# A change to a kernel

A Trainium2 kernel in Tile. Each change is traced through the code before it is run; then its result is given, and at the end why.

## The inputs

From the reference program:

~~~python
kernel_name = 'mk_seq_preln_d1_jaxref_r4_85541d'
_drawn_inputs = setup_inputs
def setup_inputs(seed: int=0):
    np.random.seed(seed)
    _w = jnp.asarray
    def _L0_attn_setup():
        import jax, jax.numpy as jnp
        import numpy as np
        B, T, D, H = (64, 128, 256, 256)
        key = jax.random.key(seed)
        k1, k2, k3 = jax.random.split(key, 3)
        scale = 0.02
        return {'x': jax.random.normal(k1, (B, T, D), dtype=jnp.float32), 'Wi': jax.random.normal(k2, (H, D), dtype=jnp.float32) * scale, 'bi': jnp.zeros((H,), dtype=jnp.float32), 'Wh': jax.random.normal(k3, (H, H), dtype=jnp.float32) * scale, 'bh': jnp.zeros((H,), dtype=jnp.float32)}
    _L0_attn_in = _L0_attn_setup()
    def _L0_ffn_setup():
        import jax, jax.numpy as jnp
        import numpy as np
        B, T, D = (4, 512, 256)
        H, DH, E, SEL = (8, 64, 5, 2)
        def _topk_mask(logits, k):
            _, idx = jax.lax.top_k(logits, k)
            return jnp.sum(jax.nn.one_hot(idx, logits.shape[-1], dtype=logits.dtype), axis=-2)
        key = jax.random.key(seed)
        ks = jax.random.split(key, 7)
        s = 0.02
        x = jax.random.normal(ks[0], (B, T, D), dtype=jnp.float32)
        Wq = jax.random.normal(ks[1], (D, H * DH), dtype=jnp.float32) * s
        Wk = jax.random.normal(ks[2], (D, H * DH), dtype=jnp.float32) * s
        Ws = jax.random.normal(ks[3], (D, H * E), dtype=jnp.float32) * s
        Wd = jax.random.normal(ks[4], (D, H * E), dtype=jnp.float32) * s
        Wv = jax.random.normal(ks[5], (E, D, DH), dtype=jnp.float32) * s
        Wo = jax.random.normal(ks[6], (E, DH, D), dtype=jnp.float32) * s
        return {'x': x, 'Wq': Wq, 'Wk': Wk, 'Ws': Ws, 'Wd': Wd, 'Wv': Wv, 'Wo': Wo}
    _L0_ffn_in = _L0_ffn_setup()
    _d = {'L0_attn_x': _L0_attn_in['x'], 'L0_attn_Wi': _L0_attn_in['Wi'], 'L0_attn_bi': _L0_attn_in['bi'], 'L0_attn_Wh': _L0_attn_in['Wh'], 'L0_attn_bh': _L0_attn_in['bh'], 'L0_ffn_Wq': _L0_ffn_in['Wq'], 'L0_ffn_Wk': _L0_ffn_in['Wk'], 'L0_ffn_Ws': _L0_ffn_in['Ws'], 'L0_ffn_Wd': _L0_ffn_in['Wd'], 'L0_ffn_Wv': _L0_ffn_in['Wv'], 'L0_ffn_Wo': _L0_ffn_in['Wo']}
    _x0 = _d['L0_attn_x']
    _d['L0_attn_x'] = jax.random.normal(jax.random.fold_in(jax.random.key(seed), 1), (2, 2048, 256), dtype=_x0.dtype)
    del _x0
    return _d
def setup_inputs(seed=0):
    import zlib
    import numpy as np
    out = dict(_drawn_inputs(seed))
    spreads = {'L0_attn_bi': (0.0, 0.1), 'L0_attn_bh': (0.0, 0.1)}
    factors = {'L0_ffn_Wq': 8.0,
     'L0_ffn_Wk': 8.0,
     'L0_ffn_Ws': 7.448,
     'L0_ffn_Wd': 5.795,
     'L0_ffn_Wv': 2.752,
     'L0_ffn_Wo': 2.773}
    for name, (base, spread) in spreads.items():
        noise = np.random.default_rng([zlib.crc32(name.encode()), seed]).standard_normal(out[name].shape)
        drawn = base * np.exp(spread * noise) if base else spread * noise
        out[name] = jnp.asarray(drawn.astype(out[name].dtype))
    for name, factor in factors.items():
        out[name] = (out[name] * factor).astype(out[name].dtype)
    return out
~~~

## The kernel

This version passes the check below. Parts that the changes do not touch are left out, as marked.

~~~python
from contextlib import ExitStack
import concourse.bass as bass
import concourse.tile as tile
from concourse import mybir
from concourse.masks import make_identity
from concourse._compat import with_exitstack
F32 = mybir.dt.float32
I32 = mybir.dt.int32
AF = mybir.ActivationFunctionType
ALU = mybir.AluOpType
AX = mybir.AxisListType
P = 128
EPS = 1e-5
PSUM = bass.MemoryType.PSUM
# ... lines 15 to 30 left out
):
    nc = tc.nc
    B, T, D = x.shape
    E, _, DH = Wv.shape
    H = Wq.shape[1] // DH
    KC = D // P
    NCH = T // P
    NP = H // 2
    QB = 512
    NQ = T // QB
    QS = QB // P
    ED = E * DH
    HE = H * E
    SCALE = float(DH) ** -0.5
    const = ctx.enter_context(tc.tile_pool(name="const", bufs=1))
    keep = ctx.enter_context(tc.tile_pool(name="keep", bufs=1))
    rw = ctx.enter_context(ExitStack())
    rconst = rw.enter_context(tc.tile_pool(name="rconst", bufs=1))
    xt = []
    for c in range(NCH):
        t = rconst.tile([P, B, D], F32, tag=f"x{c}", name=f"x{c}")
        xt.append(t)
    dram = ctx.enter_context(tc.tile_pool(name="dram", bufs=1, space=bass.MemoryType.DRAM))
    x1d = dram.tile([NCH, P, B, D], F32, name="x1d")
    xvd = dram.tile([B, NCH // 4, P, 4, DH, E], F32, name="xvd")
    def load_x(c):
        nc.sync.dma_start(
            out=xt[c], in_=x.rearrange("b (n s) d -> s n b d", s=NCH)[c]
        )
    load_x(0)
    wi = rconst.tile([P, KC, D], F32, name="wi")
    wh = rconst.tile([P, KC, D], F32, name="wh")
    bias = rconst.tile([P, 2, KC], F32, name="bias")
# ... lines 64 to 66 left out
    with nc.allow_non_contiguous_dma(reason="two columns of biases"):
        nc.scalar.dma_start(out=bias[:, 0, :], in_=bi.rearrange("(c p) -> p c", p=P))
        nc.scalar.dma_start(out=bias[:, 1, :], in_=bh.rearrange("(c p) -> p c", p=P))
    nc.vector.tensor_tensor(bsum, bias[:, 0, :], bias[:, 1, :], ALU.add)
    ident = const.tile([P, P], F32, name="ident")
    make_identity(nc, ident)
    for c in range(1, NCH):
        load_x(c)
    wsd = const.tile([P, KC, 2 * HE], F32, name="wsd")
    nc.scalar.dma_start(out=wsd[:, :, 0:HE], in_=Ws.rearrange("(c p) g -> p c g", p=P))
    nc.scalar.dma_start(out=wsd[:, :, HE:], in_=Wd.rearrange("(c p) g -> p c g", p=P))
    wq = const.tile([P, KC, H * DH], F32, name="wq")
    wk = const.tile([P, KC, H * DH], F32, name="wk")
    wv = const.tile([P, KC, E, DH], F32, name="wv")
    wo = const.tile([P, (ED + P - 1) // P, D], F32, name="wo")
    nc.sync.dma_start(out=wq, in_=Wq.rearrange("(c p) h -> p c h", p=P))
    nc.sync.dma_start(out=wk, in_=Wk.rearrange("(c p) h -> p c h", p=P))
    for kc in range(KC):
        nc.sync.dma_start(
            out=wv[:, kc], in_=Wv[:, kc * P : (kc + 1) * P, :].rearrange("e p k -> p e k")
        )
    wo_rows = Wo.rearrange("e k d -> (e k) d")
    o_chunks = [(i, min(P, ED - i)) for i in range(0, ED, P)]
    for i, (r0, n) in enumerate(o_chunks):
        nc.sync.dma_start(out=wo[0:n, i, :], in_=wo_rows[r0 : r0 + n, :])
    fold = const.tile([P, DH], F32, name="fold")
    nc.vector.tensor_tensor(fold, ident[:, 0:DH], ident[:, DH:P], ALU.add)
    ones32 = const.tile([P, 32], F32, name="ones32")
    nc.vector.memset(ones32, 1.0)
# ... lines 96 to 138 stand in the diff
    xi = rst.tile([P, KC, S, B, NS], F32, name="xi")
    hs = rst.tile([P, KC, S, B, NS], F32, name="hs")
    ends = rst.tile([P, KC, B, NS + 1], F32, name="ends")
# ... lines 142 to 155 stand in the diff
                    nc.tensor.transpose(
                        tp[:, kc, b, :], xn[:, b, kc * P : (kc + 1) * P], ident
# ... lines 158 to 163 stand in the diff
                    nc.tensor.matmul(
                        px.rearrange("p b n -> p (b n)"),
                        lhsT=wi[:, kc, mc * P : (mc + 1) * P],
                        rhs=xnT[:, kc].rearrange("p b n -> p (b n)"),
                        start=kc == 0,
                        stop=kc == KC - 1,
                    )
# ... lines 171 to 176 stand in the diff
    ) as ps_h, tc.tile_pool(name="ps_c", bufs=1, space=PSUM) as ps_c:
        def run(nm, from_zero, keep_states):
            prev = None if from_zero else (lambda kc, b: ends[:, kc, b, 0:NS])
            for s in range(S):
                dst = {}
                if keep_states:
                    h = hs[:, :, s]
                elif s == S - 1:
                    h = ends[:, :, :, 1:]
                else:
                    h = sp.tile([P, KC, B, NS], F32, tag="h", name=f"h{nm}_{s}")
                for b in range(B):
                    if prev is None:
                        for mc in range(KC):
                            nc.scalar.activation(h[:, mc, b, :], xi[:, mc, s, b, :], AF.Tanh)
                        continue
                    ph = [
                        ps_h.tile([P, NS], F32, tag=f"ph{b}_{mc}", name=f"ph{nm}_{s}_{b}_{mc}")
                        for mc in range(KC)
                    ]
                    pre = sp.tile([P, KC, NS], F32, tag=f"pre{b}", name=f"pre{nm}_{s}_{b}")
                    for mc in range(KC):
# ... lines 199 to 206 left out
                        nc.vector.tensor_tensor(
                            pre[:, mc, :], ph[mc], xi[:, mc, s, b, :], ALU.add
# ... lines 209 to 212 left out
        run("b", False, True)
        N = KC * B * NS
        off = sp.tile([P, KC, B, NS], F32, tag="off", bufs=1, name="off")
        nc.vector.tensor_tensor(off, hs[:, :, S - 1], ends[:, :, :, 1:], ALU.subtract)
        good = sp.tile([P, KC, B, NS], F32, tag="good", bufs=1, name="good")
        nc.vector.tensor_scalar(good, off, TOL, None, ALU.is_le)
        nc.vector.scalar_tensor_tensor(good, off, -TOL, good, ALU.is_ge, ALU.mult)
        count = sp.tile([P, 1], F32, tag="count", bufs=1, name="count")
        nc.vector.tensor_reduce(count, good.rearrange("p c b n -> p (c b n)"), AX.X, ALU.add)
        pc = ps_c.tile([1, 1], F32, tag="pc", name="pc")
        nc.tensor.matmul(pc, lhsT=count, rhs=ones, start=True, stop=True)
        again = sp.tile([1, 1], I32, tag="again", bufs=1, name="again")
        nc.vector.tensor_scalar(again, pc, float(P * N) - 0.5, None, ALU.is_lt)
        flag = nc.values_load(again[0:1, 0:1], min_val=0, max_val=1)
        with tc.If(flag > 0):
# ... lines 228 to 317 stand in the diff
    ps_s = att.enter_context(tc.tile_pool(name="ps_s", bufs=2, space=PSUM))
    ps_o = att.enter_context(tc.tile_pool(name="ps_o", bufs=2, space=PSUM))
    ps_m = att.enter_context(tc.tile_pool(name="ps_m", bufs=2, space=PSUM))
    def misc(shape, nm):
        return ps_m.tile(shape, F32, tag="m", name=nm)
    heads = [(b, h) for b in range(B) for h in range(H)]
    units = [(i, n) for i in range(len(heads)) for n in range(NQ)]
    NT = len(units) * U_T
    k_of, v_of, q_of, xq_of, y_of = {}, {}, {}, {}, {}
    ring, part_of, low_of, o_of, es_of = {}, {}, {}, {}, {}
    HC = NCH // 2
    R = 32
    def keys(i, part):
        b, h = heads[i]
        if part == 0:
# ... lines 333 to 339 stand in the diff
                nc.tensor.matmul(
                    pk[g * R : (g + 1) * R],
                    lhsT=wk[:, kc, d0 : d0 + R],
                    rhs=xc[:, kc, c0 // 2 : (c0 + HC) // 2, o, :],
                    start=kc == 0,
                    stop=kc == KC - 1,
                    tile_position=(0, g * R),
                )
        nc.scalar.copy(k_of[i][:, c0 // 2 : (c0 + HC) // 2, :], pk)
    def queries(i, part):
        b, h = heads[i]
        pq = misc([P, QB], f"pq{i}_{part}")
        for kc in range(KC):
            for g in range(4):
                n, d0 = 2 * part + g // 2, h * DH + g % 2 * R
# ... lines 355 to 361 stand in the diff
                )
        q = ap.tile([P, QB], F32, tag="q", name=f"q{i}_{part}")
        qs = ap.tile([P, QB], F32, tag="qs", name=f"qs{i}_{part}")
        nc.scalar.mul(q, pq, -SCALE)
        nc.sync.dma_start(out=qs[0:DH, :], in_=q[DH:P, :])
        nc.sync.dma_start(out=qs[DH:P, :], in_=q[0:DH, :])
        q_of[i, 2 * part] = (q, qs)
        q_of[i, 2 * part + 1] = (qs, q)
    def experts(b, c):
        if c % 4 == 0:
            xq_of["x", b] = ap.tile([P, 4, DH, E], F32, tag="xw", bufs=1, name=f"xw{b}_{c}")
        pv = misc([P, E, DH], f"pv{b}_{c}")
# ... lines 374 to 380 stand in the diff
            )
        nc.scalar.copy(xq_of["x", b][:, c % 4], pv.rearrange("p e k -> p k e"))
        if c % 4 == 3:
            nc.sync.dma_start(out=xvd[b, c // 4], in_=xq_of["x", b])
    def fetch(i, part):
        xq = ap.tile([P, 4, DH, E], F32, tag="xq", bufs=1, name=f"xq{i}_{part}")
        nc.sync.dma_start(out=xq, in_=xvd[heads[i][0], part])
        xq_of[i, part] = xq
    def mix(i, part):
# ... lines 390 to 398 stand in the diff
    def mix_sum(i, part):
        pr = xq_of.pop(("p", i, part))
        nc.vector.tensor_reduce(v_of[i][:, 4 * part : 4 * part + 4, :], pr, AX.X, ALU.add)
    def scores(t):
        i, n = units[t // HC]
        c = t % HC
        ss = ps_s.tile([P, 2, QB], F32, tag="s", name=f"s{t}")
        for g in range(4):
            for o in range(2):
                half = slice(o * DH, (o + 1) * DH)
                nc.tensor.matmul(
                    ss[g * R : (g + 1) * R, o, :],
                    lhsT=k_of[i][half, c, g * R : (g + 1) * R],
                    rhs=q_of[i, n][o][half, :],
                    start=True,
# ... lines 414 to 417 left out
    def stage(t, ss):
        u, c = t // HC, t % HC
        if c == 0:
            part_of[u] = ap.tile([P, HC], F32, tag="part", name=f"part{u}")
        p = ap.tile([P, 2, QB], F32, tag="p", bufs=RING, name=f"p{t}")
        nc.vector.tensor_scalar(
            p, ss, 1.0, None, ALU.mult, ALU.min, accum_out=part_of[u][:, c : c + 1]
        )
        ring[t] = p
        if c == HC - 1:
            one = ap.tile([P, 1], F32, tag="one", name=f"one{u}")
            nc.vector.tensor_reduce(one, part_of.pop(u), AX.X, ALU.min)
            part_of["one", u] = one
    def turn_low(u):
        pl = misc([P, P], f"pl{u}")
        nc.tensor.transpose(pl, part_of.pop(("one", u)).to_broadcast([P, P]), ident)
        part_of["pl", u] = pl
    def spread_low(u):
        low_of[u] = ap.tile([P, 1], F32, tag="low", name=f"low{u}")
        nc.vector.tensor_reduce(low_of[u], part_of.pop(("pl", u)), AX.X, ALU.min)
    def exponential(t):
        nc.scalar.activation(ring[t], ring[t], AF.Exp, scale=-1.0, bias=low_of[t // HC])
    def add_up(t):
# ... lines 441 to 443 left out
        if c == 1:
            es_of[u] = ap.tile([P, 2, QB], F32, tag="es", name=f"es{u}")
        nc.gpsimd.tensor_tensor(
            es_of[u], ring[t], ring[t - 1] if c == 1 else es_of[u], ALU.add
        )
    def products(t):
        u, c = t // HC, t % HC
        i, _ = units[u]
        if c == 0:
            o_of[u] = ps_o.tile([P, QB], F32, tag="o", name=f"o{u}")
# ... lines 454 to 463 left out
        ring.pop(t)
    def take(u):
        os = ap.tile([P, QB], F32, tag="os", bufs=1, name=f"os{u}")
        nc.scalar.copy(os, o_of.pop(u))
        o_of["s", u] = os
    def close(u):
        i, n = units[u]
        b, h = heads[i]
        os, es = o_of.pop(("s", u)), es_of.pop(u)
        pc = misc([P, QB], f"pc{u}")
        po = pc[:, 0 : QS * DH].rearrange("p (s k) -> p s k", k=DH)
        pd = pc[:, QS * DH : QS * (DH + R)]
        pt = pc[:, QS * (DH + R) :]
        pr = pt.rearrange("p (s r) -> p s r", r=R)[:, :, 0]
        for s in range(QS):
            nc.tensor.matmul(
                po[:, s, :], lhsT=os[:, s * P : (s + 1) * P], rhs=fold, start=True, stop=True
            )
        eq = es.rearrange("p o (s g r) -> p o g s r", g=4, r=R)
        for o in range(2):
            for g in range(4):
                nc.tensor.matmul(
                    pd[g * R : (g + 1) * R, :],
                    lhsT=ones32,
                    rhs=eq[:, o, g],
                    start=o == 0,
                    stop=o == 1,
                    tile_position=(0, g * R),
                )
        nc.vector.transpose(pt, pd)
        nc.vector.tensor_scalar(
# ... lines 495 to 501 stand in the diff
        )
        if h == 0:
            y_of[b, n] = ap.tile([P, QS, E, DH], F32, tag="y", bufs=NQ, name=f"y{b}_{n}")
        y = y_of[b, n]
        my = y if h == 0 else ap.tile([P, QS, E, DH], F32, tag="pro", bufs=1, name=f"pro{u}")
        nc.vector.tensor_tensor(
            my,
            po.unsqueeze(2).to_broadcast([P, QS, E, DH]),
            mr.unsqueeze(3).to_broadcast([P, QS, E, DH]),
            ALU.mult,
        )
        o_of["p", u] = (y, my)
    def gather(u):
# ... lines 515 to 520 stand in the diff
        py = misc([P, len(o_chunks), P], f"py{b}_{c}")
        for k, (r0, m) in enumerate(o_chunks):
            nc.tensor.transpose(py[0:m, k, :], yf[:, r0 : r0 + m], ident)
        yT = ap.tile([P, len(o_chunks), P], F32, tag="yT", bufs=1, name=f"yT{b}_{c}")
        full = sum(m == P for _, m in o_chunks)
        nc.scalar.copy(yT[:, 0:full, :], py[:, 0:full, :])
        for k, (r0, m) in enumerate(o_chunks):
            if m < P:
                nc.scalar.copy(yT[0:m, k, :], py[0:m, k, :])
        z = ap.tile([P, D], F32, tag="z", name=f"z{b}_{c}")
        nc.sync.dma_start(out=z, in_=x1d[c, :, b, :])
        yT_of[b, c] = (yT, z)
    def project_out(b, c):
        yT, z = yT_of.pop((b, c))
        pz = misc([P, D], f"pz{b}_{c}")
        for k, (r0, m) in enumerate(o_chunks):
# ... lines 537 to 539 left out
                rhs=wo[0:m, k, :],
                start=k == 0,
                stop=k == len(o_chunks) - 1,
            )
        nc.vector.tensor_tensor(z, pz, z, ALU.add)
        nc.sync.dma_start(out=out[b].rearrange("(n s) d -> s n d", s=NCH)[c], in_=z)
    first, before, behind = {}, {}, {}
    def at(table, T, f, *a):
        table.setdefault(T, []).append(lambda: f(*a))
    H_T = NQ * U_T
    for i, (b, h) in enumerate(heads):
        T0 = i * H_T
        if i > 0:
            at(before, T0 - 2 * U_T + 1, keys, i, 0)
# ... lines 554 to 568 stand in the diff
        at(first, T1, turn_low, u)
        at(before, T1, spread_low, u)
        at(before, T1 + LAG, take, u)
        at(before, T1 + LAG + 1, close, u)
        at(behind, T1 + LAG + 2, gather, u)
        if h == H - 1:
            for s in range(QS):
                at(behind, T1 + LAG + 3 + s, turn_out, b, n * QS + s)
                at(before, T1 + LAG + 4 + s, project_out, b, n * QS + s)
    with tc.manual_schedule():
# ... lines 579 to 586 stand in the diff
            old = [t for t in (2 * (T - LAG), 2 * (T - LAG) + 1) if 0 <= t < 2 * NT]
            for t in exp:
                exponential(t)
                add_up(t)
            for t in new:
                ss = scores(t)
                stage(t, ss)
            for t in old:
                products(t)
            for f in first.pop(T, []):
                f()
            for f in before.pop(T, []):
                f()
# ... lines 600 to 613 stand in the diff
    gd = dram.tile([P, NCH, B, 2 * HE], F32, name="gd")
    with tc.If(flag > 0):
        with tc.tile_pool(name="rows", bufs=1) as rows, tc.tile_pool(
            name="row2", bufs=2
# ... lines 618 to 625 stand in the diff
                    wqk = rows.tile([P, 2, KC, DH], F32, tag="wqk", name=f"wqk{b}")
                    gv = rows.tile([P, NCH, E], F32, tag="gv", name=f"gv{b}")
                    gm = rows.tile([P, NCH, E], F32, tag="gm", name=f"gm{b}")
                    for j, W in enumerate((Wq, Wk)):
                        nc.sync.dma_start(
                            out=wqk[:, j],
                            in_=W.rearrange("(c p) h -> p c h", p=P)[:, :, bass.ds(h * DH, DH)],
                        )
                    with nc.allow_non_contiguous_dma(reason="gates of one head"):
                        nc.sync.dma_start(out=gv, in_=gd[:, :, b, bass.ds(h * E, E)])
                        nc.sync.dma_start(out=gm, in_=gd[:, :, b, bass.ds(h * E + HE, E)])
                    va = rows.tile([P, NCH, DH], F32, tag="va", name=f"va{b}")
                    for part in range(4):
                        xa = rows.tile([P, 4, DH, E], F32, tag="xa", name=f"xa{b}_{part}")
                        nc.sync.dma_start(out=xa, in_=xvd[b, part])
                        pa = rows.tile([P, 4, DH, E], F32, tag="pa", name=f"pa{b}_{part}")
                        w = gv[:, 4 * part : 4 * part + 4, :]
                        nc.vector.tensor_tensor(
                            pa, xa, w.unsqueeze(2).to_broadcast([P, 4, DH, E]), ALU.mult
                        )
                        nc.vector.tensor_reduce(
                            va[:, 4 * part : 4 * part + 4, :], pa, AX.X, ALU.add
                        )
                    qk = rows.tile([DH, 2, NQ * QB], F32, tag="qk", name=f"qk{b}")
                    for j, f in enumerate((SCALE, 1.0)):
                        for n in range(NQ):
                            pj = ps_b.tile([DH, QB], F32, tag="pj", name=f"pj{b}_{j}_{n}")
                            for kc in range(KC):
# ... lines 654 to 660 stand in the diff
                            nc.scalar.mul(qk[:, j, n * QB : (n + 1) * QB], pj, f)
                    for c in range(NCH):
                        sa = ps_a.tile([P, NQ * QB], F32, tag="sa", name=f"sa{b}_{c}")
                        for n in range(NQ):
                            nc.tensor.matmul(
                                sa[:, n * QB : (n + 1) * QB],
                                lhsT=qk[:, 0, c * P : (c + 1) * P],
                                rhs=qk[:, 1, n * QB : (n + 1) * QB],
                                start=True,
                                stop=True,
                            )
                        ma = row2.tile([P, 1], F32, tag="ma", name=f"ma{b}_{c}")
                        nc.vector.tensor_reduce(ma, sa, AX.X, ALU.max)
                        na = row2.tile([P, 1], F32, tag="na", name=f"na{b}_{c}")
                        nc.vector.tensor_scalar(na, ma, -1.0, None, ALU.mult)
                        ea = row2.tile([P, NQ * QB], F32, tag="ea", name=f"ea{b}_{c}")
                        nc.scalar.activation(ea, sa, AF.Exp, bias=na)
                        da = row2.tile([P, 1], F32, tag="da", name=f"da{b}_{c}")
                        nc.vector.tensor_reduce(da, ea, AX.X, ALU.add)
                        oa = ps_a.tile([P, DH], F32, tag="oa", name=f"oa{b}_{c}")
                        for j in range(NCH):
                            pt = ps_b.tile([P, P], F32, tag="pj", name=f"pt{b}_{c}_{j}")
                            nc.tensor.transpose(pt, ea[:, j * P : (j + 1) * P], ident)
                            eT = row2.tile([P, P], F32, tag="eT", name=f"eT{b}_{c}_{j}")
                            nc.scalar.copy(eT, pt)
                            nc.tensor.matmul(
# ... lines 687 to 690 left out
                                stop=j == NCH - 1,
# ... lines 692 to 694 left out
                        mra = row2.tile([P, E], F32, tag="mra", name=f"mra{b}_{c}")
                        nc.vector.tensor_scalar(mra, gm[:, c, :], ra, None, ALU.mult)
                        pra = row2.tile([P, E, DH], F32, tag="pra", name=f"pra{b}_{c}")
                        nc.vector.tensor_tensor(
                            pra,
                            oa.unsqueeze(1).to_broadcast([P, E, DH]),
                            mra.unsqueeze(2).to_broadcast([P, E, DH]),
                            ALU.mult,
                        )
                        nc.vector.tensor_tensor(ya[:, c], ya[:, c], pra, ALU.add)
                for c in range(NCH):
# ... lines 706 to 708 left out
                    za = row2.tile([P, D], F32, tag="za", name=f"za{b}_{c}")
                    nc.sync.dma_start(out=za, in_=x1d[c, :, b, :])
                    for k, (r0, m) in enumerate(o_chunks):
                        nc.tensor.transpose(pya[0:m, k, :], yf[:, r0 : r0 + m], ident)
                        nc.scalar.copy(yTa[0:m, k, :], pya[0:m, k, :])
                    pza = ps_a.tile([P, D], F32, tag="oa", name=f"pza{b}_{c}")
                    for k, (r0, m) in enumerate(o_chunks):
# ... lines 716 to 722 left out
                    nc.vector.tensor_tensor(za, pza, za, ALU.add)
                    nc.sync.dma_start(out=out[b].rearrange("(n s) d -> s n d", s=NCH)[c], in_=za)
# ... lines 725 to 736 left out
):
# ... lines 738 to 740 left out
    ins = {
        "x": L0_attn_x,
        "WiT": np.asarray(L0_attn_Wi).T,
        "bi": L0_attn_bi,
        "WhT": np.asarray(L0_attn_Wh).T,
# ... lines 746 to 766 left out
~~~

## The check

Each version is built for the chip and then run in the instruction-level simulator with its race detector on. The run must end, and the outputs must be finite and agree with the reference within bounds. A version can fail by a data race, a semaphore race, a deadlock, NaN or inf, wrong values, a read of memory that it has not written, or a refusal by the build. The simulator fills memory that was never written with NaN and refuses most reads of bytes that still belong to an earlier tile. Tile gives a tile its slot at its first write; tiles of one tag take their slots in the order in which the code first writes them, while other ready work may be reordered; a deadlock over slots is found when the kernel is built. The race detector takes semaphore waits and drains, with what follows from them, as order. Queue order serves between TensorE's matmuls and transposes, except in the row-tile case below; on another engine it does not order a compute instruction's write after an earlier compute instruction's read, whatever the distance. It also counts as data races, when nothing orders them, two engines on one PSUM bank and 32-partition quadrant, reads included; two matmuls from different row tiles of one tiling mode into one bank and quadrant; and two Pool instructions in which different Q7 cores both read or both write the same 16 partitions, the cores being counted from each operand's start partition. A wait on an engine's compute instruction covers its earlier compute instructions. Most reads of SBUF or PSUM bytes last written under another tensor's name are refused, padding included.

## Change 1, to the kernel above

~~~diff
--- before.py
+++ after.py
@@ -96,43 +96,36 @@
     unit = const.tile([P, 1], F32, name="unit")
     nc.vector.memset(unit, 1.0)
     den_low = const.tile([P, B * H * NQ], F32, name="den_low")
-    lower = const.tile([P, E, E], F32, name="lower")
-    nc.vector.memset(lower, 0.0)
-    for e in range(1, E):
-        nc.vector.memset(lower[:, e, 0:e], 1.0)
-    xn2T = keep.tile([P, KC, B, T], F32, name="xn2T")
-    gates_all = keep.tile([P, NCH, B, 2 * HE], F32, name="gates_all")
-    gates = [gates_all[:, c] for c in range(NCH)]
-    def layer_norm(pool, dst, src, nm):
-        st = pool.tile([P, B, 6], F32, tag="ln_st", name=f"st{nm}")
-        mv = pool.tile([P, B, 2], F32, tag="ln_mv", name=f"mv{nm}")
-        for b in range(B):
-            nc.vector.bn_stats(st[:, b, :], src[:, b, :])
-            nc.vector.bn_aggr(mv[:, b, :], st[:, b, :])
-        v = pool.tile([P, B], F32, tag="ln_v", name=f"v{nm}")
-        nc.vector.tensor_scalar(v, mv[:, :, 1], EPS, None, ALU.add)
-        half = pool.tile([P, B], I32, tag="ln_i", name=f"i{nm}")
-        nc.vector.tensor_scalar(half, v.bitcast(I32), 1, None, ALU.logical_shift_right)
-        y = pool.tile([P, B], I32, tag="ln_y", name=f"y{nm}")
-        nc.vector.tensor_scalar(y, half, -1.0, float(0x5F3759DF), ALU.mult, ALU.add)
-        y = y.bitcast(F32)
-        for n in range(4):
-            a = pool.tile([P, B], F32, tag="ln_a", name=f"a{nm}_{n}")
+    xT_of = [keep.tile([P, KC, T], F32, name=f"xT{b}") for b in range(B)]
+    gates_of = [keep.tile([P, NCH, 2 * HE], F32, name=f"gates{b}") for b in range(B)]
+    gl_of = {}
+    def new_logits(b, k):
+        gl_of[b, k] = keep.tile([P, NCH // 2, 2 * HE], F32, tag=f"gl{k}", name=f"gl{b}_{k}")
+    def stats(dst, src):
+        nc.vector.bn_stats(dst[0], src)
+        nc.vector.bn_aggr(dst[1], dst[0])
+    def roots(pool, var, n, nm):
+        got = {}
+        def begin():
+            v = pool.tile([P, n], F32, tag="rt_v", name=f"v{nm}")
+            nc.vector.tensor_scalar(v, var, EPS, None, ALU.add)
+            half = pool.tile([P, n], I32, tag="rt_i", name=f"i{nm}")
+            nc.vector.tensor_scalar(half, v.bitcast(I32), 1, None, ALU.logical_shift_right)
+            y = pool.tile([P, n], I32, tag="rt_y", name=f"y{nm}")
+            nc.vector.tensor_scalar(y, half, -1.0, float(0x5F3759DF), ALU.mult, ALU.add)
+            got["v"], got["y"] = v, y.bitcast(F32)
+        def better(k):
+            v, y = got["v"], got["y"]
+            a = pool.tile([P, n], F32, tag="rt_a", name=f"a{nm}_{k}")
             nc.vector.scalar_tensor_tensor(a, y, -0.5, y, ALU.mult, ALU.mult)
-            h = pool.tile([P, B], F32, tag="ln_h", name=f"h{nm}_{n}")
+            h = pool.tile([P, n], F32, tag="rt_h", name=f"h{nm}_{k}")
             nc.vector.tensor_tensor(h, a, v, ALU.mult)
-            z = pool.tile([P, B], F32, tag="ln_z", name=f"z{nm}_{n}")
+            z = pool.tile([P, n], F32, tag="rt_z" if k < 3 else "rt_r", name=f"z{nm}_{k}")
             nc.vector.scalar_tensor_tensor(z, h, 1.5, y, ALU.add, ALU.mult)
-            y = z
-        for b in range(B):
-            nc.vector.tensor_scalar(
-                dst[:, b, :],
-                src[:, b, :],
-                mv[:, b, 0:1],
-                y[:, b : b + 1],
-                ALU.subtract,
-                ALU.mult,
-            )
+            got["y"] = z
+        return got, [begin] + [lambda k=k: better(k) for k in range(4)]
+    def offset(dst, mean, root):
+        nc.vector.scalar_tensor_tensor(dst, mean, -1.0, root, ALU.mult, ALU.mult)
     S = NCH
     NS = P
     rst = rw.enter_context(tc.tile_pool(name="rst", bufs=1))
@@ -142,14 +135,52 @@
     ones = rst.tile([P, 1], F32, name="ones")
     nc.vector.memset(ends, 0.0)
     nc.vector.memset(ones, 1.0)
+    GRP = 4
     with tc.tile_pool(name="prep", bufs=2) as pp, tc.tile_pool(
-        name="lna", bufs=3
+        name="lna", bufs=2
     ) as lnp, tc.tile_pool(name="ps_xi", bufs=4, space=PSUM) as ps_xi, tc.tile_pool(
-        name="ps_t", bufs=2, space=PSUM
-    ) as ps_t:
-        for c in range(NCH):
-            xn = pp.tile([P, B, D], F32, tag="xn", name=f"xn{c}")
-            layer_norm(lnp, xn, xt[c], f"a{c}")
+        name="ps_t", bufs=3, space=PSUM
+    ) as ps_t, tc.manual_schedule():
+        norm_of, made = {}, {}
+        def measure(g):
+            st = lnp.tile([P, GRP, B, 6], F32, tag="st", name=f"sta{g}")
+            mv = lnp.tile([P, GRP, B, 2], F32, tag="mv", name=f"mva{g}")
+            for j in range(GRP):
+                for b in range(B):
+                    stats((st[:, j, b, :], mv[:, j, b, :]), xt[g * GRP + j][:, b, :])
+            mvf = mv.rearrange("p j b t -> p (j b) t")
+            got, ops = roots(lnp, mvf[:, :, 1], GRP * B, f"a{g}")
+            for f in ops:
+                f()
+            nb = lnp.tile([P, GRP * B], F32, tag="nb", name=f"nba{g}")
+            offset(nb, mvf[:, :, 0], got["y"])
+            norm_of[g] = (mv, got["y"], nb)
+        def norm_in(c):
+            mv, r, nb = norm_of[c // GRP]
+            j = c % GRP
+            xn = pp.tile([P, B, D], F32, tag="xn", bufs=3, name=f"xn{c}")
+            for b in range(B):
+                k = j * B + b
+                if b == 0:
+                    nc.scalar.activation(
+                        xn[:, b, :],
+                        xt[c][:, b, :],
+                        AF.Identity,
+                        scale=r[:, k : k + 1],
+                        bias=nb[:, k : k + 1],
+                    )
+                else:
+                    nc.gpsimd.tensor_scalar(
+                        xn[:, b, :],
+                        xt[c][:, b, :],
+                        r[:, k : k + 1],
+                        nb[:, k : k + 1],
+                        ALU.mult,
+                        ALU.add,
+                    )
+            made[c] = xn
+        def turn_in(c):
+            xn = made.pop(c)
             tp = ps_t.tile([P, KC, B, P], F32, tag="tp", name=f"tpa{c}")
             for kc in range(KC):
                 for b in range(B):
@@ -158,6 +189,9 @@
                     )
             xnT = pp.tile([P, KC, B, P], F32, tag="xnT", name=f"xnT{c}")
             nc.vector.tensor_copy(xnT, tp)
+            made["T", c] = xnT
+        def project_in(c):
+            xnT = made.pop(("T", c))
             for mc in range(KC):
                 px = ps_xi.tile([P, B, P], F32, tag="px", name=f"px{c}_{mc}")
                 for kc in range(KC):
@@ -171,6 +205,16 @@
                 nc.scalar.activation(
                     xi[:, mc, c], px, AF.Identity, bias=bsum[:, mc : mc + 1]
                 )
+        measure(0)
+        for c in range(NCH + 2):
+            if c < NCH:
+                if c % GRP == 1 and c // GRP + 1 < NCH // GRP:
+                    measure(c // GRP + 1)
+                norm_in(c)
+            if 1 <= c < NCH + 1:
+                turn_in(c - 1)
+            if c >= 2:
+                project_in(c - 2)
     TOL = 4 * 2.0**-23
     with tc.tile_pool(name="step", bufs=3) as sp, tc.tile_pool(
         name="ps_h", bufs=1, space=PSUM
@@ -228,90 +272,113 @@
             with tc.For_i(0, NS - 2, 1):
                 nc.vector.tensor_copy(ends[:, :, :, 1:], hs[:, :, S - 1])
                 run("c", False, True)
+    HN = NCH // 2
+    base = const.tile([P, E], F32, name="base")
+    for e in range(E):
+        nc.gpsimd.memset(base[:, e : e + 1], float(E - 1 - e))
+    def choose(pool, scratch, b, c0, nm):
+        G = 8 * 2 * H
+        got = {}
+        def pair(d):
+            if d == 1:
+                got[0] = pool.tile([P, G, E], F32, tag="rank", bufs=1, name=f"rank{nm}")
+            rank = got[0]
+            if d == 1:
+                nc.scalar.copy(rank, base.unsqueeze(1).to_broadcast([P, G, E]))
+            g = gl_of[b, c0 // HN].rearrange("p c (g e) -> p (c g) e", e=E)
+            w = E - d
+            above = scratch([P, G, w], f"ge{nm}_{d}")
+            nc.vector.tensor_tensor(above, g[:, :, 0:w], g[:, :, d:], ALU.is_ge)
+            nc.vector.tensor_tensor(rank[:, :, d:], rank[:, :, d:], above, ALU.add)
+            nc.vector.tensor_tensor(rank[:, :, 0:w], rank[:, :, 0:w], above, ALU.subtract)
+        def settle():
+            sg = scratch([P, 8, HE], f"sg{nm}")
+            nc.scalar.activation(sg, gl_of[b, c0 // HN][:, :, 0:HE], AF.Sigmoid)
+            gt = gates_of[b][:, c0 : c0 + 8, :]
+            nc.vector.tensor_scalar(
+                gt.rearrange("p c (g e) -> p (c g) e", e=E), got[0], 1.5, None, ALU.is_lt
+            )
+            nc.vector.tensor_tensor(gt[:, :, 0:HE], gt[:, :, 0:HE], sg, ALU.mult)
+        return [lambda d=d: pair(d) for d in range(1, E)] + [settle]
     with tc.tile_pool(name="rnn", bufs=2) as rp, tc.tile_pool(
-        name="ln", bufs=3
-    ) as lnp, tc.tile_pool(name="ps_tb", bufs=2, space=PSUM) as ps_t, tc.tile_pool(
+        name="ln", bufs=2
+    ) as lnp, tc.tile_pool(name="ps_tb", bufs=3, space=PSUM) as ps_t, tc.tile_pool(
         name="ps_g", bufs=2, space=PSUM
-    ) as ps_g:
-        def after(c):
-            x1 = xt[c]
-            xn = rp.tile([P, B, D], F32, tag="xn2", name=f"xn2_{c}")
-            gl = rp.tile([P, B, 2 * HE], F32, tag="gl", name=f"gl{c}")
-            def residual():
-                tp = ps_t.tile([P, B, KC, P], F32, tag="tp", name=f"tpb{c}")
-                for b in range(B):
-                    for kc in range(KC):
-                        nc.tensor.transpose(
-                            tp[:, b, kc, :],
-                            hs[:, kc, c, b, :],
-                            ident,
-                        )
-                nc.vector.tensor_tensor(
-                    x1, x1, tp.rearrange("p b c d -> p b (c d)"), ALU.add
+    ) as ps_g, tc.manual_schedule():
+        mv2 = lnp.tile([P, NCH, 2], F32, tag="mv2", bufs=1, name="mv2")
+        root_of, x2_of = {}, {}
+        def residual(c):
+            tp = ps_t.tile([P, B, KC, P], F32, tag="tp", name=f"tpb{c}")
+            for b in range(B):
+                for kc in range(KC):
+                    nc.tensor.transpose(tp[:, b, kc, :], hs[:, kc, c, b, :], ident)
+            nc.vector.tensor_tensor(
+                xt[c], xt[c], tp.rearrange("p b c d -> p b (c d)"), ALU.add
+            )
+            nc.sync.dma_start(out=x1d[c], in_=xt[c])
+            st = lnp.tile([P, 6], F32, tag="st2", name=f"stb{c}")
+            stats((st, mv2[:, c, :]), xt[c][:, 0, :])
+        def root(k):
+            m = mv2[:, k * HN : (k + 1) * HN, :]
+            got, ops = roots(lnp, m[:, :, 1], HN, f"b{k}")
+            for f in ops:
+                f()
+            nb = lnp.tile([P, HN], F32, tag="nb2", name=f"nbb{k}")
+            offset(nb, m[:, :, 0], got["y"])
+            root_of[k] = (got["y"], nb)
+        def norm(c):
+            r, nb = root_of[c // HN]
+            k = c % HN
+            xn = rp.tile([P, D], F32, tag="xn2", bufs=4, name=f"xn2_{c}")
+            if c % 2:
+                nc.scalar.activation(
+                    xn, xt[c][:, 0, :], AF.Identity, scale=r[:, k : k + 1], bias=nb[:, k : k + 1]
                 )
-                nc.sync.dma_start(out=x1d[c], in_=x1)
-            def norm():
-                layer_norm(lnp, xn, x1, f"b{c}")
-            def turn():
-                tp = ps_t.tile([P, KC, B, P], F32, tag="tp", name=f"tpc{c}")
-                for kc in range(KC):
-                    for b in range(B):
-                        nc.tensor.transpose(
-                            tp[:, kc, b, :], xn[:, b, kc * P : (kc + 1) * P], ident
-                        )
-                nc.vector.tensor_copy(xn2T[:, :, :, c * P : (c + 1) * P], tp)
-            def logits():
-                pg = ps_g.tile([P, B, 2 * HE], F32, tag="pg", name=f"pg{c}")
-                for b in range(B):
-                    for kc in range(KC):
-                        nc.tensor.matmul(
-                            pg[:, b, :],
-                            lhsT=xn2T[:, kc, b, c * P : (c + 1) * P],
-                            rhs=wsd[:, kc, :],
-                            start=kc == 0,
-                            stop=kc == KC - 1,
-                        )
-                nc.vector.tensor_copy(gl, pg)
-            def choose():
-                G = B * 2 * H
-                g = gl.rearrange("p b (h e) -> p (b h) e", e=E)
-                other = g.unsqueeze(2).to_broadcast([P, G, E, E])
-                own = g.unsqueeze(3).to_broadcast([P, G, E, E])
-                gt = rp.tile([P, G, E, E], F32, tag="gt", bufs=1, name=f"gt{c}")
-                eq = rp.tile([P, G, E, E], F32, tag="eq", bufs=1, name=f"eq{c}")
-                nc.vector.tensor_tensor(gt, other, own, ALU.is_gt)
-                nc.vector.tensor_tensor(eq, other, own, ALU.is_equal)
-                eqf = eq.rearrange("p g e f -> p g (e f)")
-                nc.vector.tensor_tensor(
-                    eqf,
-                    eqf,
-                    lower.rearrange("p e f -> p (e f)").unsqueeze(1).to_broadcast([P, G, E * E]),
-                    ALU.mult,
+            else:
+                nc.gpsimd.tensor_scalar(
+                    xn, xt[c][:, 0, :], r[:, k : k + 1], nb[:, k : k + 1], ALU.mult, ALU.add
                 )
-                nc.vector.tensor_tensor(gt, gt, eq, ALU.add)
-                rank = rp.tile([P, G, E], F32, tag="rank", name=f"rank{c}")
-                nc.vector.tensor_reduce(rank, gt, AX.X, ALU.add)
-                nc.vector.tensor_scalar(
-                    gates[c].rearrange("p b (h e) -> p (b h) e", e=E),
-                    rank,
-                    1.5,
-                    None,
-                    ALU.is_lt,
+            x2_of[c] = xn
+        def turn(c):
+            xn = x2_of.pop(c)
+            tp = ps_t.tile([P, KC, P], F32, tag="tp", name=f"tpc{c}")
+            for kc in range(KC):
+                nc.tensor.transpose(tp[:, kc, :], xn[:, kc * P : (kc + 1) * P], ident)
+            nc.scalar.copy(xT_of[0][:, :, c * P : (c + 1) * P], tp)
+        def logits(c):
+            if c % HN == 0:
+                new_logits(0, c // HN)
+            pg = ps_g.tile([P, 2 * HE], F32, tag="pg", name=f"pg{c}")
+            for kc in range(KC):
+                nc.tensor.matmul(
+                    pg,
+                    lhsT=xT_of[0][:, kc, c * P : (c + 1) * P],
+                    rhs=wsd[:, kc, :],
+                    start=kc == 0,
+                    stop=kc == KC - 1,
                 )
-                sg = rp.tile([P, B, HE], F32, tag="sg", name=f"sg{c}")
-                nc.scalar.activation(sg, gl[:, :, 0:HE], AF.Sigmoid)
-                nc.vector.tensor_tensor(
-                    gates[c][:, :, 0:HE], gates[c][:, :, 0:HE], sg, ALU.mult
-                )
-            return [residual, norm, turn, logits, choose]
+            nc.scalar.copy(gl_of[0, c // HN][:, c % HN, :], pg)
         for c in range(NCH):
-            for f in after(c):
-                f()
+            residual(c)
+            if c % HN == HN - 1:
+                root(c // HN)
+            if c >= HN:
+                norm(c - HN)
+                if c - HN >= 1:
+                    turn(c - HN - 1)
+                if c - HN >= 2:
+                    logits(c - HN - 2)
+        for c in range(NCH - HN, NCH + 2):
+            if c < NCH:
+                norm(c)
+            if c - 1 < NCH:
+                turn(c - 1)
+            logits(c - 2)
     rw.close()
     U_T = NCH // 4
     LE = U_T + 1
     LAG = U_T + 2
-    RING = 2 * (LAG + 1) + 2
+    RING = 2 * (LAG + 1) + 1
     TINY = 2.0**-60
     att = ctx.enter_context(ExitStack())
     ap = att.enter_context(tc.tile_pool(name="attn", bufs=2))
@@ -333,7 +400,7 @@
             k_of[i] = ap.tile([P, HC, P], F32, tag="k", name=f"k{i}")
         pk = misc([P, HC // 2, P], f"pk{i}_{part}")
         c0 = part * HC
-        xc = xn2T[:, :, b, :].rearrange("p k (c o n) -> p k c o n", o=2, n=P)
+        xc = xT_of[b].rearrange("p k (c o n) -> p k c o n", o=2, n=P)
         for kc in range(KC):
             for g in range(4):
                 o, d0 = g // 2, h * DH + g % 2 * R
@@ -355,7 +422,7 @@
                 nc.tensor.matmul(
                     pq[g * R : (g + 1) * R, :],
                     lhsT=wq[:, kc, d0 : d0 + R],
-                    rhs=xn2T[:, kc, b, n * QB : (n + 1) * QB],
+                    rhs=xT_of[b][:, kc, n * QB : (n + 1) * QB],
                     start=kc == 0,
                     stop=kc == KC - 1,
                     tile_position=(0, g * R),
@@ -374,7 +441,7 @@
         for kc in range(KC):
             nc.tensor.matmul(
                 pv.rearrange("p e k -> p (e k)"),
-                lhsT=xn2T[:, kc, b, c * P : (c + 1) * P],
+                lhsT=xT_of[b][:, kc, c * P : (c + 1) * P],
                 rhs=wv[:, kc].rearrange("p e k -> p (e k)"),
                 start=kc == 0,
                 stop=kc == KC - 1,
@@ -390,9 +457,10 @@
         b, h = heads[i]
         if part == 0:
             v_of[i] = ap.tile([P, NCH, DH], F32, tag="v", name=f"v{i}")
-        w = gates_all[:, 4 * part : 4 * part + 4, b, h * E : (h + 1) * E]
+        w = gates_of[b][:, 4 * part : 4 * part + 4, h * E : (h + 1) * E]
         pr = ap.tile([P, 4, DH, E], F32, tag="pr", bufs=1, name=f"pr{i}_{part}")
-        nc.vector.tensor_tensor(
+        eng = nc.vector if i > 0 else nc.gpsimd
+        eng.tensor_tensor(
             pr, xq_of.pop((i, part)), w.unsqueeze(2).to_broadcast([P, 4, DH, E]), ALU.mult
         )
         xq_of["p", i, part] = pr
@@ -495,7 +563,7 @@
             pr, pr, TINY, None, ALU.max, ALU.min, accum_out=den_low[:, u : u + 1]
         )
         nc.vector.reciprocal(pr, pr)
-        mask = gates_all[:, n * QS : (n + 1) * QS, b, HE + h * E : HE + (h + 1) * E]
+        mask = gates_of[b][:, n * QS : (n + 1) * QS, HE + h * E : HE + (h + 1) * E]
         mr = ap.tile([P, QS, E], F32, tag="mr", name=f"mr{u}")
         nc.vector.tensor_tensor(
             mr, mask, pr.unsqueeze(2).to_broadcast([P, QS, E]), ALU.mult
@@ -515,6 +583,50 @@
         y, pr = o_of.pop(("p", u))
         if y is not pr:
             nc.vector.tensor_tensor(y, y, pr, ALU.add)
+    mv2 = ap.tile([P, NCH, 2], F32, tag="mv2", bufs=1, name="mv2b")
+    later_of = {}
+    def x_fetch(c, nm):
+        xs = ap.tile([P, D], F32, tag="xs", name=f"xs{nm}{c}")
+        nc.sync.dma_start(out=xs, in_=x1d[c, :, 1, :])
+        later_of[nm, c] = xs
+    def x_stats(c):
+        st = ap.tile([P, 6], F32, tag="st2", name=f"st2_{c}")
+        stats((st, mv2[:, c, :]), later_of.pop(("m", c)))
+    root_got, root_ops = roots(ap, mv2[:, :, 1], NCH, "c")
+    def x_offset():
+        nb = ap.tile([P, NCH], F32, tag="nb2", bufs=1, name="nb2b")
+        offset(nb, mv2[:, :, 0], root_got["y"])
+        root_got["nb"] = nb
+    def x_norm(c):
+        xs = later_of.pop(("n", c))
+        xn = ap.tile([P, D], F32, tag="xn2", name=f"xn2b_{c}")
+        nc.scalar.activation(
+            xn,
+            xs,
+            AF.Identity,
+            scale=root_got["y"][:, c : c + 1],
+            bias=root_got["nb"][:, c : c + 1],
+        )
+        later_of["x", c] = xn
+    def x_turn(c):
+        xn = later_of.pop(("x", c))
+        tp = misc([P, KC, P], f"tpd{c}")
+        for kc in range(KC):
+            nc.tensor.transpose(tp[:, kc, :], xn[:, kc * P : (kc + 1) * P], ident)
+        nc.scalar.copy(xT_of[1][:, :, c * P : (c + 1) * P], tp)
+    def x_logits(c):
+        if c % HN == 0:
+            new_logits(1, c // HN)
+        pg = misc([P, 2 * HE], f"pgb{c}")
+        for kc in range(KC):
+            nc.tensor.matmul(
+                pg,
+                lhsT=xT_of[1][:, kc, c * P : (c + 1) * P],
+                rhs=wsd[:, kc, :],
+                start=kc == 0,
+                stop=kc == KC - 1,
+            )
+        nc.scalar.copy(gl_of[1, c // HN][:, c % HN, :], pg)
     yT_of = {}
     def turn_out(b, c):
         yf = y_of[b, c // QS][:, c % QS].rearrange("p e k -> p (e k)")
@@ -554,15 +666,34 @@
             at(before, T0 - 2 * U_T + 3, queries, i, 0)
             at(before, T0 - U_T + 1, keys, i, 1)
         at(before, T0 + 1, queries, i, 1)
+        if i == 0:
+            for c in range(NCH):
+                at(behind, c // 4, experts, 0, c)
+            for j, f in enumerate(choose(ap, misc, 0, HN, "a1")):
+                at(before, j // 3, f)
         for part in range(4):
             T = T0 + U_T * (part - 3) if i > 0 else T0 + part
             D1 = i > 0
-            at(behind if D1 else before, T - 1 if D1 else T, fetch, i, part)
-            at(behind, T + D1, mix, i, part)
-            at(behind if D1 else before, T + 1 + D1, mix_sum, i, part)
+            if i == 1:
+                T = (8, 10, 12, 16)[part]
+            at(behind, T - 1 if D1 else T + 2, fetch, i, part)
+            at(behind, T + 1 if D1 else T + 3, mix, i, part)
+            at(behind, T + 2 if D1 else T + 4, mix_sum, i, part)
         if h == H - 3 and b + 1 < B:
             for c in range(NCH):
                 at(behind, T0 + c, experts, b + 1, c)
+    for c in range(NCH):
+        at(behind, 8 + c, x_fetch, c, "m")
+        at(behind, 10 + c, x_stats, c)
+        at(behind, 30 + 2 * c, x_fetch, c, "n")
+        at(before, 32 + 2 * c, x_norm, c)
+        at(behind, 33 + 2 * c, x_turn, c)
+        at(behind, 34 + 2 * c, x_logits, c)
+    for j, f in enumerate(root_ops + [x_offset]):
+        at(behind, 27 + j // 2, f)
+    for k in range(2):
+        for j, f in enumerate(choose(ap, misc, 1, k * HN, f"b{k}")):
+            at(behind, 51 + 16 * k + j, f)
     for u, (i, n) in enumerate(units):
         b, h = heads[i]
         T1 = (u + 1) * U_T
@@ -579,8 +710,8 @@
         keys(0, 0)
         queries(0, 0)
         keys(0, 1)
-        for c in range(NCH):
-            experts(0, c)
+        for f in choose(ap, misc, 0, 0, "a0"):
+            f()
         for T in range(NT + LAG + U_T + 5):
             new = [t for t in (2 * T, 2 * T + 1) if T < NT]
             exp = [t for t in (2 * (T - LE), 2 * (T - LE) + 1) if 0 <= t < 2 * NT]
@@ -600,14 +731,13 @@
             for f in behind.pop(T, []):
                 f()
         assert not first and not before and not behind
-    last = att.enter_context(tc.tile_pool(name="last", bufs=1))
-    worst = last.tile([P, 1], F32, name="worst")
+    worst = ap.tile([P, 1], F32, tag="one", name="worst")
     nc.vector.tensor_reduce(worst, den_low, AX.X, ALU.min)
-    low = last.tile([P, 1], F32, name="low_den")
+    low = ap.tile([P, 1], F32, tag="low", name="low_den")
     nc.vector.tensor_scalar(low, worst, TINY, None, ALU.is_le)
     pf = ps_m.tile([1, 1], F32, tag="m", name="pf")
     nc.tensor.matmul(pf, lhsT=low, rhs=unit, start=True, stop=True)
-    redo = last.tile([1, 1], I32, name="redo")
+    redo = ap.tile([1, 1], I32, tag="one", name="redo")
     nc.vector.tensor_scalar(redo, pf, 0.5, None, ALU.is_gt)
     flag = nc.values_load(redo[0:1, 0:1], min_val=0, max_val=1)
     att.close()
@@ -618,8 +748,8 @@
         ) as row2, tc.tile_pool(name="ps_a", bufs=1, space=PSUM) as ps_a, tc.tile_pool(
             name="ps_b", bufs=2, space=PSUM
         ) as ps_b:
-            nc.sync.dma_start(out=gd, in_=gates_all)
             for b in range(B):
+                nc.sync.dma_start(out=gd[:, :, b, :], in_=gates_of[b])
                 ya = rows.tile([P, NCH, E, DH], F32, tag="ya", name=f"ya{b}")
                 nc.vector.memset(ya, 0.0)
                 with tc.For_i(0, H, 1) as h:
@@ -654,7 +784,7 @@
                                 nc.tensor.matmul(
                                     pj,
                                     lhsT=wqk[:, j, kc, :],
-                                    rhs=xn2T[:, kc, b, n * QB : (n + 1) * QB],
+                                    rhs=xT_of[b][:, kc, n * QB : (n + 1) * QB],
                                     start=kc == 0,
                                     stop=kc == KC - 1,
                                 )
~~~

### Trace

1. Hunks in order. (a) `lower`, `xn2T`, `gates_all` and `layer_norm` go. `xT_of`, `gates_of`, `gl_of`, `stats`, `roots` and `offset` come. (b) The input norm becomes `measure`/`norm_in`/`turn_in`/`project_in` under `manual_schedule`; `ps_t` gets 3 buffers. (c) `choose` is rewritten with `base` and PSUM scratch; batch 0 alone is normed before attention. (d) RING goes from 16 to 15. (e) Readers move to `xT_of[b]` and `gates_of[b]`, and head 0's `mix` to Pool. (f) Batch 1's norm and logits become steps `x_*` inside the attention schedule. (g) The fetch/mix timetable moves. (h) `last` becomes tags `one` and `low`. (i) `gd` is filled per batch.

2. Sizes: KC=2, NCH=16, HN=8, HE=40, U_T=4, LAG=6, H_T=16, NT=256.

3. Does `measure` lose a tile still in use? `lnp` has 2 buffers. `measure(1)` runs at c=1, `measure(2)` at c=5. Group 0's last reader is `norm_in(3)`, before c=5, so two live sets suffice. In `roots`, z0, z1, z2 share `rt_z` with two slots; z2 needs z0's, and z0 was last read while z1 was made. The result is alone in `rt_r`. Closed.

4. Prep pipeline. At c=2: `norm_in(2)`, `turn_in(1)`, `project_in(0)`. Live `xn` is at most 2 of 3; `xnT` is 2 of 2, and `xnT0` was read by c=2's end, before `turn_in(2)` at c=3. At c=17 only `project_in(15)` runs. PSUM: `px` 4 banks plus `tp` 3 (512 floats each) is 7. Fits.

5. Norm arithmetic: `offset` gives -mean*root, and both engines compute x*r+nb. Column k=j*B+b matches `"p j b t -> p (j b) t"`. The Pool `tensor_scalar` takes only SBUF operands and two F32 [P,1] scalars; every partition start is 0, so Q7 cores keep to their own partitions.

6. Batch 0 in the rnn phase. `root(0)` runs at c=7 and `norm(0)` at c=8; `root(1)` at c=15, before `norm(8)`. The first loop ends with norm 7, turn 6, logits 5. The second begins norm 8, turn 7, logits 6, and ends with turn 15 at c=16 and logits 15 at c=17. No index is skipped. PSUM is 3+2 banks.

7. Does the new ranking agree with top-2? Rank e starts at `E - 1 - e`, as if every later element beat it. For each d, `above` = g[e] >= g[e+d] adds to the later rank and subtracts from the earlier. For equal logits the lower index wins, as with the removed `lower`. Rank below 1.5 keeps two. Scratch [P,128,4] is 512 floats, exactly one bank. Each Vector instruction has one PSUM input (`above` or `sg`), which the Trainium skill allows (PSUM page); writes are F32.

8. Gates before readers? a0 runs before the loop and writes chunks 0-7. a1 runs its steps at T=0 (three) and T=1 (two) in `before`. `mix(0,2)`, the first to need chunk 8, is at T=5. The first `close` is at T=11. The two `rank` tiles share one slot but follow each other entirely.

9. Head 0's V. `experts(0,c)` at T=c//4 writes `xvd[0,part]` at T=part; fetch follows at part+2, mix at part+3, sum at part+4. At T=4 the list holds sum(0), mix(1), fetch(2): mix(1) takes the single `pr` after sum(0), and fetch(2) takes `xq` after mix(1). Products: T=6 needs part 0 (sum T=4), T=7 part 1 (T=5), T=8 part 2 (T=6), T=9 part 3 (T=7). Mix on Pool reads only SBUF.

10. Head 1: fetches at 7, 9, 11, 15; mixes at 9, 11, 13, 17; sums at 10, 12, 14, 18. Each fetch follows the previous mix: at T=9 the order is mix(1,0), then fetch(1,1), by insertion. At T=11 the same holds. Head 1's products begin at T=22. Head 2's first sum at T=22 needs head 0's `v`, last used by products at T=21, earlier in program order.

11. Ring. At T new tiles 2T, 2T+1 join while 2T-12 is still to be popped: 14 live. Tile t reuses the slot of t-15, popped two trips earlier. Fifteen is enough. Exponentials run at T-5; `low_of[u]` is written at 4(u+1), and the unit's first exponential is at 4u+5.

12. Batch 1. `x_stats(0)` and `x_fetch(2)` are both at T=10; the c=0 entry was appended first, so two `xs` slots hold. Last stats T=25, roots from T=27, offset at T=29, `x_norm(0)` at T=32. Turn at 33+2c, logits at 34+2c; last logits T=64. `choose` b0 starts at 51 (chunk 7 logits at 48), b1 at 67 and settles at 71. Batch 1's experts start at T=80, its first mix is after T=115. `gl0` is rewritten at T=34, long after a0's reads. `x1d` is a DRAM tile, so the fetch is tracked against the store.

13. PSUM `misc` has two slots. Between `turn_low` in `first` and `spread_low` in `before` at the same T, at most one `project_out` allocates; keys and queries fall on odd T, and new misc users in `before` are only a1 at T=0 and 1. No cycle over slots.

14. Do `xT0` and `xT1` get separate slots? They have no `tag` and live in `keep` with one buffer. If they shared one, `x_turn(0)` at T=33 would need a slot that keys and queries still read: a deadlock. The tiles have distinct explicit `name`s, and no assigned variable of their own exists inside a comprehension, so a tag drawn from the name gives separate slots. This is the least certain point; no printed line settles it.

15. SBUF during attention, in bytes with 32-byte padding. `attn`: k 8192, q and qs 8192, xw/xq/pr 15360, v 8192, p 61440, part/one/low 192, es 8192, os 2048, mr 192, y 20480, pro 5120, yT 1536, z 2048, xs and xn2 4096, rank 2560, st2/mv2/nb2 256, seven `rt_` tags 896: 148992. Printed `const` tiles: 15680. `keep`: 32768+10240+5120 = 48128. The sum is 212800 against about 208 KiB = 212992 (the Trainium skill, SBUF page). It fits narrowly on the printed tiles; unseen lines could add to it. The cut of RING agrees with this budget.

16. Tail: `worst` and `redo` share `one` (2 slots), `low_den` uses `low`; each is written before read. `gd[:, :, b, :]` is filled from `gates_of[b]` before that batch's head loop reads it. Shapes agree.

17. Weighing: no race, unwritten read or slot cycle followed from the printed lines. Residual risks are the narrow SBUF total (H) and the untagged `xT_of` tiles (D). The riskiest new access is head 0's `xq`/`pr` chain on Pool, closed by the insertion order of `at(behind, T + 3, mix...)` before the next part's `at(behind, T + 2, fetch...)`. The forecast is a pass.

Verdict before the run: it passes the check (chance of passing: 82 in 100).

### Result

The version passed the check. It also gave the right result on a Trainium2 chip.

## Why change 1 passed

A near version deadlocked:

~~~text
DeadlockException: Deadlock detected!
Tile xq0_2_2483 (needed by I-2484, InstDMACopy from kernel.py::454) is waiting for a slot of tag 'xq' of pool 'attn' (bufs=1); all of that tag's slots are held by xq1_0_2451.
Tile s14_2562 (needed by I-2563, InstMatmult from kernel.py::477) is waiting for a slot of tag 's' of pool 'ps_s' (bufs=2); all of that tag's slots are held by s12_2523, s13_2534.
If the tiles on a line above must be live at the same time, raise bufs= for their tag or give some of them another tag.
  line 891, in kernel: with tile.TileContext(nc) as tc:
~~~

From that version to this one:

~~~diff
--- before.py
+++ after.py
@@ -675,4 +675,6 @@
             T = T0 + U_T * (part - 3) if i > 0 else T0 + part
             D1 = i > 0
+            if i == 1:
+                T = (8, 10, 12, 16)[part]
             at(behind, T - 1 if D1 else T + 2, fetch, i, part)
             at(behind, T + 1 if D1 else T + 3, mix, i, part)
~~~

The easiest break is the single `xq` slot (`bufs=1`) where head 1's fetches meet head 0's. Head 0 fetches part p at T=p+2 and mixes it at p+3: fetches at 2, 3, 4, 5, mixes at 3, 4, 5, 6. `T = (8, 10, 12, 16)[part]` puts head 1's fetches at 7, 9, 11, 15 and its mixes at 9, 11, 13, 17. The first, at 7, comes after head 0's last mix at 6, and each later fetch follows the previous mix.

Without those two lines head 1 uses `T0 + U_T * (part - 3)`, which is 4 for part 0: fetch at 3, mix at 5. At T=3 `xq1_0` comes after `xq0_1`, before `xq0_2` at T=4. `xq1_0` therefore holds the slot that `xq0_2` wants, while the T=5 list puts `mix(0, 2)` ahead of `mix(1, 0)`, the reader that would free it. The two run on different engines, Pool and Vector; what ties them is the single `pr` slot, which in code order must go to `mix(0, 2)` first. This matches the message's first line. The `s14` line is likely a consequence: Vector, stuck at `mix(1, 0)`, cannot drain `s12` and `s13`. The deciding rule, that tiles of one tag get slots in code order of first writes, comes from the check's statement; the message names the holder.

The trace in hindsight. The forecast was right. Step 10 decided it: its times for head 1, 7, 9, 11, 15 and 9, 11, 13, 17, recount correctly. It never set the fetch at 7 against head 0's last mix at 6, though, and step 17 credits head 0's own insertion order, which does not protect the handover between heads.

Step 11 is false in part: "popped two trips earlier" holds for t=2T (2T-15 is popped at T-2), while for t=2T+1 the tile 2T-14 is popped at T-1; RING=15 still suffices. Step 7's "Each Vector instruction has one PSUM input" is loose: the `is_ge` and `is_lt` instructions of `choose` have none, and one is the limit, which holds.

Step 14 rested on a guess about tags; the pass settles that the `xT_of` tiles do not deadlock. Step 15's 212800 recounts, and the build settles that the whole, unseen lines included, fits.

To carry over. When a retimed hand schedule makes two heads share a one-slot tag, list fetch and mix times of both heads together and check that no later head's fetch falls before the earlier head's last mix.
